# A change to a kernel

A Trainium2 kernel in Tile for eight cores. Each change is traced through the code before it is run; then its result is given, and at the end why.

## The inputs

From the reference program:

~~~python
kernel_name = 'mk_vit_tower_d1_tok_img512_r4_b5b8f3'
~~~

The reference program's inputs, by name, type and shape, before any split over the cores:

~~~text
x: bfloat16 [64, 112, 112, 3]
L0_tok_conv_w: bfloat16 [16, 16, 15, 128]
L0_tok_conv_b: bfloat16 [128]
L0_tok_gamma: bfloat16 [128]
L0_tok_beta: bfloat16 [128]
L0_tok_dense_w: bfloat16 [128, 128]
L0_tok_dense_b: bfloat16 [128]
L0_attn_gamma: bfloat16 [128]
L0_attn_w_qkv: bfloat16 [128, 1536]
L0_attn_w_out: bfloat16 [512, 128]
L0_ffn_Wg: bfloat16 [128, 8]
L0_ffn_W1: bfloat16 [8, 128, 512]
L0_ffn_b1: bfloat16 [8, 512]
L0_ffn_W2: bfloat16 [8, 512, 128]
L0_ffn_b2: bfloat16 [8, 128]
~~~

## The kernel

This version passes the check below.

~~~python
import numpy as np
import ml_dtypes
import concourse.tile as tile
from concourse import mybir
ACT = mybir.ActivationFunctionType
ALU = mybir.AluOpType
AX = mybir.AxisListType
E = mybir.EngineType
BF = mybir.dt.bfloat16
F32 = mybir.dt.float32
NIMG, GRID, D = 8, 7, 128
NT = GRID * GRID
TOK = NIMG * NT
NP = 4
PT = 2 * NT
W = 336
def input_shard_spec():
    return {"x": (("core_a", "core_b", "hbm"), None, None, None),
            "L0_tok_conv_w": (None, None, None, ("core_a", "core_b", "hbm"))}
def _bf(a):
    return np.asarray(a, dtype=np.float32).astype(ml_dtypes.bfloat16)
def _consts():
    pos = np.arange(NT, dtype=np.float64)
    inv = 1.0 / 10000.0 ** (np.arange(0, 64, 2, dtype=np.float64) / 64)
    fr = np.repeat(pos[:, None] * inv[None, :], 2, axis=-1)
    cos, sin = np.cos(fr).T, np.sin(fr).T
    cs = np.zeros((128, 2, 4, NT), np.float32)
    for h in range(2):
        cs[64 * h:64 * h + 64, 0] = cos[:, None, :]
        cs[64 * h:64 * h + 64, 1] = sin[:, None, :]
    mask = np.zeros((128, 1), np.float32)
    for H in range(2):
        for g in range(2):
            for r in range(32):
                q = r if H == 0 else 24 + r
                ok = (q % 7 != 0) if g == 0 else (q % 7 != 6)
                mask[64 * H + 32 * g + r, 0] = 1.0 if ok else 0.0
    onehot = np.zeros((64, 8, 64), np.float32)
    for h in range(8):
        onehot[h, h, :] = 1.0
    oh = np.zeros((128, 512), np.float32)
    oh[0:64] = onehot.reshape(64, 512)
    oh[64:128] = onehot.reshape(64, 512)
    return _bf(np.concatenate([np.eye(128), mask], axis=1)), _bf(np.concatenate([cs.reshape(128, -1), oh], axis=1))
def kernel(tc: tile.TileContext, ins: dict, outs: list) -> None:
    nc = tc.nc
    HT = 2 * PT
    pre = "L0_"
    x, conv_w = ins["x"], ins[pre + "tok_conv_w"]
    id_np, cs_np = _consts()
    id_d = nc.inline_tensor(id_np, name="c_id")
    cs_d = nc.inline_tensor(cs_np, name="c_cs")
    out = outs[0]
    with (
        tc.sbuf_pool(name="const", bufs=1) as cp,
        tc.sbuf_pool(name="work", bufs=2) as wp,
        tc.psum_pool(name="ps", bufs=1) as pp,
    ):
        turns = {"n": 0, "late": False}
        def mmt(shape, name, dt=F32, tag=None):
            if tag == "acc":
                return pp.tile(shape, dt, name=name, tag="acc", bufs=1)
            if tag == "r":
                return ep.tile(shape, dt, name=name, tag="r", bufs=4)
            if tag == "mm":
                return pp.tile(shape, dt, name=name, tag="mm", bufs=1)
            if tag == "mm2":
                return em.tile(shape, dt, name=name, tag="mm2", bufs=2)
            turns["n"] += 1
            if turns["late"] or turns["n"] % 3 == 0:
                return pp.tile(shape, dt, name=name, tag="mm", bufs=1)
            return mmt(shape, name, dt, tag="mm2")
        early = tc.psum_pool(name="ps_early", bufs=1)
        ep = early.__enter__()
        early2 = tc.psum_pool(name="ps_early2", bufs=1)
        em = early2.__enter__()
        def bank(shape, name, dt=F32):
            return ep.tile(shape, dt, name=name, tag="r", bufs=4)
        X = cp.tile([128, 10, W], BF, name="X")
        nc.vector.memset(X[0:32, 0, :], 0.0)
        nc.vector.memset(X[96:128, 0, :], 0.0)
        warm = cp.tile([128, 512], BF, name="warm")
        nc.vector.memset(warm[:], 0.0)
        tiny = cp.tile([1, 2], F32, name="tiny")
        wide = cp.tile([128, 9 * 128], BF, name="wide")
        nc.vector.memset(wide[:], 0.0)
        xq = x[:, :, :, :].rearrange("i h w c -> (i h) (w c)").rearrange("(q r) c -> q r c", r=16)
        idt = cp.tile([128, 129], BF, name="idt")
        nc.sync.dma_start(out=idt[:], in_=id_d[:, :])
        mask = idt[:, 128:129]
        wpk = cp.tile([128, 128], BF, name="wpk")
        nc.gpsimd.memset(wpk[:], 0.0)
        wall = cp.tile([128, 8, 128], BF, name="wall")
        for H in range(2):
            q0 = 24 * H
            nc.scalar.dma_start(out=X[64 * H:64 * H + 32, 1:9, :], in_=xq[q0:q0 + 32, 0:8, :])
            nc.sync.dma_start(out=X[64 * H + 32:64 * H + 64, 1:9, :], in_=xq[q0:q0 + 32, 8:16, :])
        wn = cp.tile([128, 2, 240], BF, name="wn")
        nc.scalar.dma_start(out=wn[:], in_=conv_w[:, :, :, :].rearrange("(h a) b c d -> (a b) h (c d)", h=2))
        nc.gpsimd.dma_start(out=X[64:96, 0, :], in_=xq[23:55, 15, :])
        nc.gpsimd.dma_start(out=X[32:64, 0, :], in_=xq[1:33, 0, :])
        nc.sync.dma_start(out=X[1:32, 0, :], in_=xq[0:31, 15, :])
        nc.sync.dma_start(out=X[96:127, 0, :], in_=xq[25:56, 0, :])
        XB = cp.tile([128, 7, 3, 32], BF, name="XB")
        nc.gpsimd.memset(XB[:], 0.0)
        cols = cp.tile([128, 4], BF, name="cols")
        cb_c, ga_c, be_c, gq_c = (cols[:, i:i + 1] for i in range(4))
        for i, n in enumerate(("tok_conv_b", "tok_gamma", "tok_beta")):
            nc.gpsimd.dma_start(out=cols[:, i:i + 1], in_=ins[pre + n][:].unsqueeze(1))
        dw = cp.tile([128, 128], BF, name="dw")
        nc.sync.dma_start(out=dw[:], in_=ins[pre + "tok_dense_w"][:, :])
        db = cp.tile([1, 128], BF, name="db")
        nc.sync.dma_start(out=db[:], in_=ins[pre + "tok_dense_b"][:].unsqueeze(0))
        b2 = cp.tile([8, 128], BF, name="b2")
        nc.sync.dma_start(out=b2[:], in_=ins[pre + "ffn_b2"][:, :])
        wq = cp.tile([128, 1536], BF, name="wq")
        csoh = cp.tile([128, 2 * HT + 512], BF, name="csoh")
        OH = csoh[:, 2 * HT:].rearrange("p (h m) -> p h m", h=8)
        w1n = cp.tile([128, 8, 512], BF, name="w1n")
        w1 = cp.tile([128, 8, 512], BF, name="w1")
        w1s = ins[pre + "ffn_W1"][:, :, :].rearrange("e d f -> d e f")
        wo = cp.tile([128, 4, 128], BF, name="wo")
        w2 = cp.tile([128, 8, 2, 256], BF, name="w2")
        w2s = ins[pre + "ffn_W2"][:, :, :].rearrange("e (h p k) d -> p e h (k d)", h=2, k=2)
        ident = idt[:, 0:128]
        sh = [ident] + [wide[:, 128 * i:128 * i + 128] for i in range(6)]
        bm = [wide[:, 768 + 32 * i:768 + 32 * i + 32] for i in range(4)]
        cen = wide[:, 896:1024]
        drop = wide[:, 1024:1152]
        def shifts():
            v = nc.vector
            i3 = ident.rearrange("p (a b) -> p a b", b=16)
            s3 = [None] + [t.rearrange("p (a b) -> p a b", b=16) for t in sh[1:]]
            v.tensor_copy(s3[1][:, :, 0:15], i3[:, :, 1:16])
            v.tensor_copy(s3[2][:, :, 1:16], i3[:, :, 0:15])
            v.tensor_copy(sh[3][:, 0:112], ident[:, 16:128])
            v.tensor_copy(sh[4][:, 16:128], ident[:, 0:112])
            v.tensor_copy(sh[5][:, 112:128], ident[:, 0:16])
            v.tensor_copy(sh[6][:, 0:16], ident[:, 112:128])
            v.tensor_copy(bm[0][:, 0:16], ident[:, 0:16])
            v.tensor_copy(bm[1][:, 0:16], ident[:, 112:128])
            v.tensor_copy(bm[2][:, 16:24], i3[:, :, 0])
            v.tensor_copy(bm[3][:, 24:32], i3[:, :, 15])
        def shifts2():
            v = nc.vector
            v.tensor_scalar(cen, ident, 1.0 / 128, None, op0=ALU.subtract)
            v.tensor_scalar(drop, ident, ident[:, 127:128], None, op0=ALU.subtract)
        ones = cp.tile([128, 128], BF, name="ones")
        twos = cp.tile([8, 128], BF, name="twos")
        mhalf = cp.tile([128, 2], F32, name="mhalf")
        wg = cp.tile([128, 8], BF, name="wg")
        xnT = [cp.tile([128, 212], BF, name=f"xnT{H}") for H in range(2)]
        qk = [cp.tile([128, 8, 212], BF, name=f"qk{H}") for H in range(2)]
        mx = [cp.tile([128, 128], BF, name=f"mx{p}") for p in range(NP)]
        wi = [cp.tile([PT, 2, 128], BF, name=f"wi{p}") for p in range(NP)]
        va = [cp.tile([128, 8, 65], BF, name=f"v{p}") for p in range(NP)]
        EX = [cp.tile([128, 2, 212], BF, name=f"ex{p}") for p in range(NP)]
        def pool_prep():
            nc.gpsimd.memset(mhalf[:], -0.5)
            nc.gpsimd.dma_start(out=cols[:, 3:4], in_=ins[pre + "attn_gamma"][:].unsqueeze(1))
            for H in range(2):
                nc.gpsimd.memset(xnT[H][:, HT:], 0.0)
                nc.gpsimd.memset(qk[H][:, :, HT:], 0.0)
            for p in range(NP):
                nc.gpsimd.memset(mx[p][:], 0.0)
                nc.gpsimd.memset(va[p][:, :, 64:65], 1.0)
                nc.gpsimd.memset(EX[p][:, :, HT:], 1.0)
                nc.gpsimd.memset(wi[p][:, :, 127:128], 1.0)
            nc.gpsimd.dma_start(out=wg[:], in_=ins[pre + "ffn_Wg"][:, :])
            nc.gpsimd.dma_start(
                out=w1[127:128].rearrange("p e f -> p (e f)"),
                in_=ins[pre + "ffn_b1"][:, :].rearrange("e f -> (e f)").unsqueeze(0))
        order = tc.manual_schedule(engines={E.PE, E.Activation, E.DVE, E.Pool, E.SP})
        order.__enter__()
        SP = {0: bank([128, 512], "ps_warm")}
        def spin(n):
            for i in range(n):
                nc.tensor.matmul(SP[0][:], lhsT=warm[:, 0:128], rhs=warm[:], start=True, stop=True)
        nc.scalar.activation(tiny[:], warm[0:1, 0:2], ACT.Exp)
        spin(9)
        maskf = cp.tile([128, 1], F32, name="maskf")
        nc.vector.tensor_copy(maskf[:], mask)
        shifts()
        shifts2()
        nc.gpsimd.memset(ones[:], 1.0)
        nc.gpsimd.memset(twos[:], 2.0)
        def chan(h, s):
            return wn[:, h, 48 * s:48 * s + 48]
        XJ = cp.tile([128, 7, 8, 48], BF, name="XJ")
        xm = X[:, 1:9, :].rearrange("p a (j e) -> p j a e", j=7)
        xj = X[:, 1:9, :].rearrange("p a (j b c) -> p a j b c", j=7, b=16)
        XT = cp.tile([128, 4, 7, 128], BF, name="XT")
        def turn(kt):
            rows = 128 if kt < 3 else 96
            tp = bank([128, 7, 128], "ps_xt", BF)
            for j in range(7):
                src = (XJ[:, j].rearrange("p a (b c) -> p (a b) c", c=3)[:, :, kt] if kt < 3
                       else XB[:, j].rearrange("p c b -> p (c b)"))
                nc.tensor.transpose(tp[0:rows, j, :], src, ident)
            if kt != 1:
                nc.vector.tensor_copy(XT[0:rows, kt], tp[0:rows])
            else:
                nc.scalar.copy(XT[0:rows, kt], tp[0:rows])
        for j0, j1 in ((0, 2), (2, 4), (4, 6), (6, 7)):
            nc.vector.tensor_copy(XJ[:, j0:j1], xm[:, j0:j1])
        nc.scalar.activation(XB[:, :, :, 0:16], X[:, 0, :].rearrange("p (j b c) -> p j c b", j=7, b=16),
                             ACT.Copy, scale=maskf[:, 0:1])
        for c in range(3):
            nc.scalar.copy(XB[:, 1:7, c, 16:24], xj[:, :, 0:6, 15, c].rearrange("p a j -> p j a"))
            nc.scalar.copy(XB[:, 0:6, c, 24:32], xj[:, :, 1:7, 0, c].rearrange("p a j -> p j a"))
        turn(0)
        psw = mmt([128, 2, 48], "ps_we")
        for h in range(2):
            mm = [(sh[s], chan(h, s)) for s in range(5)]
            mm.append((sh[5], chan(1, 3)) if h == 0 else (sh[6], chan(0, 4)))
            for i, (l, r) in enumerate(mm):
                nc.tensor.matmul(psw[:, h], lhsT=l, rhs=r, start=(i == 0), stop=(i == 5))
        ps = mmt([128, 2, 16], "ps_wb")
        for g in range(2):
            for c in range(3):
                o = ps[32 * c:32 * c + 32, g, :]
                mm = [(bm[0], chan(0, 3)) if g == 0 else (bm[1], chan(1, 4)),
                      (bm[2], chan(g, 1)), (bm[3], chan(g, 2))]
                for i, (l, r) in enumerate(mm):
                    nc.tensor.matmul(o, lhsT=l, rhs=r[:, 16 * c:16 * c + 16],
                                     start=(i == 0), stop=(i == 2), tile_position=(0, 32 * c))
        wk = wpk[:].rearrange("p (d g k) -> p g k d", g=2, k=4)
        nc.vector.tensor_copy(wk[:, :, 0:3], psw[:].rearrange("p g (c d) -> p g c d", c=3))
        nc.vector.tensor_copy(wk[0:96, :, 3], ps[0:96])
        nc.vector.memset(wq[0:1, 0:2], 0.0)
        nc.sync.dma_start(out=wq[:], in_=ins[pre + "attn_w_qkv"][:, :])
        nc.sync.dma_start(out=w1n[:, 0:4], in_=w1s[:, 0:4])
        nc.sync.dma_start(out=w1n[:, 4:8], in_=w1s[:, 4:8])
        nc.sync.dma_start(out=csoh[:], in_=cs_d[:, :])
        nc.sync.dma_start(out=wo[:], in_=ins[pre + "attn_w_out"][:, :].rearrange("(m p) d -> p m d", p=128))
        nc.sync.dma_start(out=w2[:, 0:4], in_=w2s[:, 0:4])
        nc.sync.dma_start(out=w2[:, 4:8], in_=w2s[:, 4:8])
        with tc.collective(replica_groups=[list(range(8))], shared_outs=[wall[:]], sems=1) as cc:
            (recv,) = cc.sems
            inc = cc.remote_dma_broadcast_einops(wall[:], wpk[:], remote_sem=recv, repeat="R p f -> S p R f")
            cc.wait_inc(recv, inc, acquire=[wall[:]])
        pool_prep()
        turn(1)
        turn(2)
        turn(3)
        spin(2)
        gd = cp.tile([128, 128], BF, name="gd")
        nc.vector.tensor_scalar(gd[:], dw[:], ga_c[:, 0:1], None, op0=ALU.mult)
        beb = cp.tile([128, 128], BF, name="beb")
        nc.vector.tensor_scalar(beb[:], ones[:], be_c[:, 0:1], None, op0=ALU.mult)
        gc = cp.tile([128, 129], BF, name="gc")
        nc.vector.memset(gc[:, 128:129], 1.0 / 128)
        biasB = cp.tile([128, 128], F32, name="biasB")
        wr = cp.tile([128, 512, 2], BF, name="wr")
        wrf = wr[:].rearrange("p i two -> p (i two)")
        wv2 = wq[:, 0:1024].rearrange("p (i two) -> p i two", two=2)
        wallf = wall[:].rearrange("p r f -> p (r f)")
        yT = cp.tile([128, TOK], BF, name="yT")
        ysq = cp.tile([128, TOK], BF, name="ysq")
        psy = [bank([128, 196], "ps_y") for H in range(2)]
        for H in range(2):
            for n, kt in enumerate((0, 1, 2, 4, 5, 6, 3, 7)):
                g, c = kt // 4, kt % 4
                a = 68 * H + 32 * g
                if c < 3:
                    l, r = wallf[:, kt::8], XT[:, c, :, a:a + 28]
                else:
                    l, r = wallf[0:96, kt::8], XT[0:96, 3, :, a:a + 28]
                nc.tensor.matmul(psy[H][:], lhsT=l, rhs=r.rearrange("p j q -> p q j"),
                                 start=(n == 0), stop=(n == 7))
            sl = slice(196 * H, 196 * H + 196)
            nc.vector.tensor_scalar(yT[:, sl], psy[H][:], cb_c[:, 0:1], None, op0=ALU.add)
            nc.vector.tensor_tensor(ysq[:, sl], yT[:, sl], yT[:, sl], op=ALU.mult)
            if H == 0:
                ps = pp.tile([128, 2, 128], F32, name="ps_gc", tag="acc", bufs=1)
                nc.tensor.matmul(ps[:, 0], lhsT=cen, rhs=gd[:], start=True, stop=True)
                nc.tensor.matmul(ps[:, 1], lhsT=beb[:], rhs=dw[:], start=True, stop=False)
                nc.tensor.matmul(ps[:, 1], lhsT=ones[0:1, :], rhs=db[:], start=False, stop=True)
                nc.vector.tensor_copy(gc[:, 0:128], ps[:, 0])
                nc.scalar.copy(biasB[:], ps[:, 1])
        SP[0] = pp.tile([128, 512], F32, name="ps_spin", tag="acc", bufs=1)
        res = cp.tile([PT, NP, 128], BF, name="res")
        def weights_w1(e):
            ps = bank([128, 512], "ps_w1")
            nc.tensor.matmul(ps[:], lhsT=drop, rhs=w1n[:, e], start=True, stop=True)
            nc.scalar.copy(w1[0:127, e], ps[0:127])
        def rsq(t, tag):
            n = t.shape[1]
            s = wp.tile([PT, n], F32, name="lns_" + tag)
            nc.gpsimd.tensor_tensor(s[:], t[:], mhalf[0:PT, 0:n], op=ALU.pow)
            return s
        H0, H1, WT, T = {}, {}, {}, {}
        def norm1(H):
            ps = mmt([128, 2, 132], "ps_h0")
            for j in range(2):
                ts = slice(PT * (2 * H + j), PT * (2 * H + j) + PT)
                nc.tensor.matmul(ps[0:PT, j, 0:129], lhsT=yT[:, ts], rhs=gc[:], start=True, stop=True)
                nc.tensor.matmul(ps[0:PT, j, 129:130], lhsT=ysq[:, ts], rhs=gc[:, 128:129], start=True, stop=True)
            st = wp.tile([PT, 2, 2], F32, name="st1")
            nc.vector.tensor_copy(st[:], ps[0:PT, :, 128:130])
            nv = wp.tile([PT, 2], F32, name="nv1")
            nc.vector.tensor_tensor(nv[:], st[:, :, 0], st[:, :, 0], op=ALU.mult)
            nc.vector.scalar_tensor_tensor(nv[:], st[:, :, 1], 1e-3, nv[:], op0=ALU.add, op1=ALU.subtract)
            T["n", H] = ps, rsq(nv, "a")
        def norm2(H):
            ps, s1 = T["n", H]
            h0 = wp.tile([PT, 2, 128], F32, name="h0")
            for j in range(2):
                nc.vector.scalar_tensor_tensor(h0[:, j], ps[0:PT, j, 0:128], s1[:, j:j + 1], biasB[0:PT, :],
                                               op0=ALU.mult, op1=ALU.add)
                H0[2 * H + j] = h0[:, j]
            T["n", H] = h0
        def norm2x():
            def dense(j):
                ps, s1 = T["n", 1]
                nc.vector.scalar_tensor_tensor(T["h", 1][:, j], ps[0:PT, j, 0:128], s1[:, j:j + 1], biasB[0:PT, :],
                                               op0=ALU.mult, op1=ALU.add)
            def bn(H, j):
                T["bs", H, j] = wp.tile([PT, 6], F32, name="bst_b", bufs=4)
                nc.vector.bn_stats(T["bs", H, j][:], T["h", H][:, j])
            def ag(H, j):
                nc.vector.bn_aggr(T["mv", H][:, j], T["bs", H, j][:])
            def t1(H):
                T["t", H] = wp.tile([PT, 2], F32, name="lnv_b")
                nc.vector.tensor_scalar(T["t", H][:], T["mv", H][:, :, 1], 1e-5, 1e-16 / 128,
                                        op0=ALU.add, op1=ALU.mult)
            def t2(H):
                t = T["t", H]
                nc.vector.tensor_tensor(t[:], t[:], T["mv", H][:, :, 1], op=ALU.max)
                T["n", H] = T["h", H], T["mv", H], rsq(t, "b")
            T["h", 0] = T["n", 0]
            T["h", 1] = wp.tile([PT, 2, 128], F32, name="h0")
            H0[2], H0[3] = (T["h", 1][:, j] for j in range(2))
            for H in range(2):
                T["mv", H] = wp.tile([PT, 2, 2], F32, name="bmv_b")
            bn(0, 0)
            bn(0, 1)
            ag(0, 0)
            dense(0)
            ag(0, 1)
            bn(1, 0)
            t1(0)
            dense(1)
            t2(0)
            ag(1, 0)
            bn(1, 1)
            ag(1, 1)
            t1(1)
            t2(1)
        def norm2b(H):
            h0 = T["n", H]
            mv = wp.tile([PT, 2, 2], F32, name="bmv_b")
            for j in range(2):
                bs = wp.tile([PT, 6], F32, name="bst_b")
                nc.vector.bn_stats(bs[:], h0[:, j])
                nc.vector.bn_aggr(mv[:, j], bs[:])
            t = wp.tile([PT, 2], F32, name="lnv_b")
            nc.vector.tensor_scalar(t[:], mv[:, :, 1], 1e-5, 1e-16 / 128, op0=ALU.add, op1=ALU.mult)
            nc.vector.tensor_tensor(t[:], t[:], mv[:, :, 1], op=ALU.max)
            T["n", H] = h0, mv, rsq(t, "b")
        def norm3(H):
            h0, mv, s2 = T["n", H]
            xn = wp.tile([PT, 2, 128], BF, name="xn")
            for j in range(2):
                nc.vector.tensor_scalar(xn[:, j], h0[:, j], mv[:, j, 0:1], s2[:, j:j + 1],
                                        op0=ALU.subtract, op1=ALU.mult)
            T["n", H] = xn
        def norm4(H):
            xn = T["n", H]
            tp = mmt([128, 2, PT], "ps_xn", BF)
            for j in range(2):
                nc.tensor.transpose(tp[:, j], xn[:, j], ident[0:PT, 0:PT])
            nc.vector.tensor_scalar(xnT[H][:, 0:HT], tp[:].rearrange("p j t -> p (j t)"), gq_c[:, 0:1], None,
                                    op0=ALU.mult)
        def project(H, m):
            ps = bank([128, 2 * HT], "ps_qk")
            for r in range(2):
                l = wq[:, 128 * m:128 * m + 128] if r == 0 else wrf[:, 128 * m:128 * m + 128]
                nc.tensor.matmul(ps[:, HT * r:HT * r + HT], lhsT=l, rhs=xnT[H][:, 0:HT], start=True, stop=True)
            src = ps
            if (H, m) != (0, 3):
                src = wp.tile([128, 2 * HT], BF, name="raw", bufs=5)
                nc.scalar.copy(src[:], ps[:])
            T["t", H, m] = src
        def turned(H, m):
            tm = wp.tile([128, 2, HT], BF, name="tm", bufs=6)
            nc.vector.tensor_tensor(tm[:].rearrange("p r t -> p (r t)"), T["t", H, m][:], csoh[:, 0:2 * HT],
                                    op=ALU.mult)
            T["t", H, m] = tm
            if m in (0, 4, 1, 5, 2):
                added(H, m, nc.gpsimd)
        def added(H, m, eng=nc.vector):
            tm = T["t", H, m]
            eng.tensor_tensor(qk[H][:, m, 0:HT], tm[:, 0], tm[:, 1], op=ALU.add)
        def values(p):
            H, j = p // 2, p % 2
            ps = bank([128, 512], "ps_v")
            for i in range(2):
                t0 = PT * j + NT * i
                nc.tensor.matmul(ps[64 * i:64 * i + 64, :], lhsT=xnT[H][:, t0:t0 + 64],
                                 rhs=wq[:, 1024:1536], start=True, stop=True, tile_position=(0, 64 * i))
            nc.scalar.copy(va[p][:, :, 0:64], ps[:].rearrange("p (h d) -> p h d", h=8))
        def scores(p):
            H, t0 = p // 2, PT * (p % 2)
            for r in range(2):
                ps = T["s", p, r] = (mmt if p < 2 else bank)([128, 4, NT], "ps_s")
                for m in range(4):
                    for i in range(2):
                        a = t0 + NT * i
                        q = qk[H][64 * r:64 * r + 64, m, a:a + 64]
                        k = qk[H][64 * r:64 * r + 64, 4 + m, a:a + NT]
                        nc.tensor.matmul(ps[64 * i:64 * i + 64, m, :], lhsT=q, rhs=k, start=True, stop=True,
                                         tile_position=(64 * r, 64 * i))
        def rowmax(p):
            for r in range(2):
                nc.vector.tensor_reduce(mx[p][:, 68 * r:68 * r + 4], T["s", p, r][:], axis=AX.X, op=ALU.max,
                                        negate=True)
        def maxima(p):
            tp = mmt([128, 128], "ps_mx", BF, tag="r" if p > 1 else None)
            nc.tensor.transpose(tp[:], mx[p][:], ident)
            mT = wp.tile([128, 128], BF, name="mT")
            if p < 2:
                nc.vector.tensor_copy(mT[:], tp[:])
            else:
                nc.scalar.copy(mT[:], tp[:])
            T["m", p] = mT
        def exps(p):
            H, t0, mT = p // 2, PT * (p % 2), T["m", p]
            for r in range(2):
                ps = mmt([128, 4, NT], "ps_st", tag=None if p < 2 else ("mm", "r")[r] if p == 3 else "mm2")
                for m in range(4):
                    for i in range(2):
                        a = t0 + NT * i
                        q = qk[H][64 * r:64 * r + 64, m, a:a + NT]
                        k = qk[H][64 * r:64 * r + 64, 4 + m, a:a + 64]
                        o = ps[64 * i:64 * i + 64, m, :]
                        nc.tensor.matmul(o, lhsT=k, rhs=q, start=True, stop=False, tile_position=(64 * r, 64 * i))
                        nc.tensor.matmul(o, lhsT=OH[64 * r:64 * r + 64, 4 * r + m, :],
                                         rhs=mT[64 * r:64 * r + 64, 64 * i:64 * i + NT],
                                         start=False, stop=True, tile_position=(64 * r, 64 * i))
                nc.scalar.activation(EX[p][:, r, 0:HT], ps[:].rearrange("p m t -> p (m t)"), ACT.Exp, scale=0.125)
        def attend1(p, fs=(0, 1)):
            ex = EX[p]
            if 0 in fs:
                rc = wp.tile([128, 2, 4], F32, name="rc")
                o = wp.tile([128, 8, 64], BF, name="o")
                T["o", p] = rc, o
            rc, o = T["o", p]
            pss = {}
            for f in fs:
                ps = pss[f] = mmt([128, 4, 65], "ps_o", tag=(None, "r", "acc", None)[p])
                for hh in range(4):
                    h = 4 * f + hh
                    m, r = h // 2, h % 2
                    for i in range(2):
                        kp = slice(64 * i, 64 * i + NT)
                        nc.tensor.matmul(ps[64 * i:64 * i + 64, hh, :], lhsT=ex[kp, r, NT * m:NT * m + 64],
                                         rhs=va[p][kp, h, :], start=True, stop=True, tile_position=(64 * i, 64 * i))
            T["ps_o", p] = pss
            if p != 1:
                attend1n(p, fs)
        def attend1n(p, fs):
            rc, o = T["o", p]
            pss = T["ps_o", p]
            for f in fs:
                nc.vector.reciprocal(rc[:, f], pss[f][:, :, 64])
            for f in fs:
                ps = pss[f]
                nc.vector.tensor_tensor(o[:, 4 * f:4 * f + 4], ps[:, :, 0:64],
                                        rc[:, f].unsqueeze(2).to_broadcast([128, 4, 64]), op=ALU.mult)
        def attend1a(p):
            attend1(p, (0,))
        def attend1b(p):
            attend1(p, (1,))
        def attend2(p):
            attend2t(p)
            attend2e(p)
        def attend2t(p):
            rc, o = T["o", p]
            tp = mmt([128, 4, 128], "ps_oT", BF, tag="mm" if p == 1 else None)
            for m in range(4):
                nc.tensor.transpose(tp[:, m], o[:, 2 * m:2 * m + 2].rearrange("p h d -> p (h d)"), ident)
            T["oT", p] = tp
        def attend2e(p):
            tp = T["oT", p]
            oT = wp.tile([128, 4, 2, NT], BF, name="oT")
            src = tp[:].rearrange("p m (i q) -> p m i q", i=2)[:, :, :, 0:NT]
            if p < 1:
                nc.scalar.copy(oT[:], src)
            else:
                nc.vector.tensor_copy(oT[:], src)
            T["o", p] = oT
        def attend3(p, fill=()):
            fill = iter(fill)
            def gap():
                for f in fill:
                    f()
                    break
            oT, h0 = T["o", p], H0[p]
            ps = mmt([128, 128], "ps_h1")
            for m in range(4):
                nc.tensor.matmul(ps[0:PT, :], lhsT=oT[:, m].rearrange("p i q -> p (i q)"), rhs=wo[:, m, :],
                                 start=(m == 0), stop=(m == 3))
            h1 = wp.tile([PT, 128], F32, name="h1", bufs=4)
            nc.vector.tensor_tensor(h1[:], ps[0:PT, :], h0, op=ALU.add)
            gap()
            T["o", p] = h1
            if p != 2:
                attend3b(p, gap)
        def attend3b(p, gap=lambda: None):
            h1 = T["o", p]
            mv = wp.tile([PT, 2], F32, name="bmv_c")
            bs = wp.tile([PT, 6], F32, name="bst_c")
            nc.vector.bn_stats(bs[:], h1[:])
            gap()
            nc.vector.bn_aggr(mv[:], bs[:])
            gap()
            t = wp.tile([PT, 1], F32, name="lnv_c")
            nc.vector.tensor_scalar(t[:], mv[:, 1:2], 1e-5, None, op0=ALU.add)
            T["o", p] = h1, mv, rsq(t, "c")
        def attend4(p):
            h1, mv, s3 = T["o", p]
            x2 = wp.tile([PT, 128], BF, name="x2", bufs=3)
            nc.vector.tensor_scalar(x2[:], h1[:], mv[:, 0:1], s3[:, 0:1], op0=ALU.subtract, op1=ALU.mult)
            T["o", p] = h1, x2
        def attend5(p):
            h1, x2 = T["o", p]
            tp = mmt([128, PT], "ps_x2", BF)
            nc.tensor.transpose(tp[:], x2[:], ident[0:PT, 0:PT])
            x2T = wp.tile([128, PT], BF, name="x2T")
            if p == 0:
                nc.scalar.copy(x2T[:], tp[:])
            else:
                nc.vector.tensor_copy(x2T[:], tp[:])
            T["o", p] = h1, x2, x2T
        def attend6(p):
            h1, x2, x2T = T["o", p]
            ps = mmt([128, 8], "ps_lg")
            nc.tensor.matmul(ps[0:PT, :], lhsT=x2T[:], rhs=wg[:], start=True, stop=True)
            m8 = wp.tile([PT, 8], F32, name="m8")
            nc.vector.max(m8[:], ps[0:PT, :])
            dd = wp.tile([PT, 1], F32, name="dd")
            nc.vector.tensor_tensor(dd[:], m8[:, 1:2], m8[:, 0:1], op=ALU.subtract)
            T["o", p] = h1, x2, dd
        def attend7(p):
            h1, x2, dd = T["o", p]
            th = wp.tile([PT, 1], F32, name="th")
            nc.scalar.activation(th[:], dd[:], ACT.Tanh, scale=0.5)
            T["o", p] = h1, x2, th
        def attend7b(p):
            h1, x2, th = T["o", p]
            pr = wp.tile([PT, 2], F32, name="pr")
            nc.vector.tensor_scalar(pr[:, 0:1], th[:], -0.5, 0.5, op0=ALU.mult, op1=ALU.add)
            nc.vector.tensor_scalar(pr[:, 1:2], th[:], 0.5, 0.5, op0=ALU.mult, op1=ALU.add)
            for i in range(2):
                nc.vector.tensor_scalar(wi[p][:, i, 0:127], x2[:, 0:127], pr[:, i:i + 1], None, op0=ALU.mult)
            H1[p] = h1
        def attend8(p):
            attend8t(p)
            attend8e(p)
        def attend8t(p):
            tp = mmt([128, 2, 128], "ps_wi", BF, tag="acc" if p == 0 else "mm")
            for i in range(2):
                nc.tensor.transpose(tp[:, i, 0:PT], wi[p][:, i, :], ident[0:PT, 0:PT])
            T["wT", p] = tp
        def attend8e(p):
            tp = T["wT", p]
            wT = wp.tile([128, 2, PT], BF, name="wT", bufs=4)
            nc.vector.tensor_copy(wT[:], tp[:, :, 0:PT])
            WT[p] = wT
        ACC = {}
        def ffn1(p, e):
            rhs = WT[p][:].rearrange("p i t -> p (i t)")
            if (8 * p + e) % 3 == 2:
                u = um.tile([128, 2, 512], F32, name="ps_u2", tag="u2", bufs=1)
            else:
                u = up.tile([128, 2, 512], F32, name="ps_u", tag="u", bufs=2)
            for s in range(4):
                hh, k = s // 2, s % 2
                nc.tensor.matmul(u[:, hh, 2 * PT * k:2 * PT * k + 2 * PT],
                                 lhsT=w1[:, e, 256 * hh + k:256 * hh + 256:2], rhs=rhs, start=True, stop=True)
            T["u", p, e] = u
        def gelu(p, e):
            u = T["u", p, e]
            g = wp.tile([128, 2, 2, 2, PT], BF, name="g", bufs=8)
            nc.scalar.activation(g[:].rearrange("p h k i t -> p h (k i t)"), u[:, :, 0:4 * PT], ACT.Gelu)
            T["g", p, e] = g
        def ffn1b(p, e):
            g = T["g", p, e]
            if (p, e) == (NP - 1, 7):
                T["g", p, e] = g, 2
                return
            gs = wp.tile([128, 2, 2, 1, PT], BF, name="gs", bufs=7)
            eng = nc.gpsimd if 8 * p + e in (1, 7, 9, 11, 17) else nc.vector
            gv = g[:].rearrange("p h k i t -> p (h k) i t")
            eng.tensor_tensor(gs[:].rearrange("p h k i t -> p (h k i) t"), gv[:, :, 0], gv[:, :, 1], op=ALU.add)
            T["g", p, e] = gs, 1
        def ffn2(p, e):
            last = p == NP - 1
            if e == 0:
                acc = ACC[p] = pp.tile([128, 128], F32, name="ps_acc", tag="acc", bufs=1)
                if last:
                    nc.tensor.matmul(acc[0:PT, :], lhsT=twos[:, 0:PT], rhs=b2[:], start=True, stop=False)
                else:
                    nc.tensor.matmul(acc[:, 0:PT], lhsT=b2[:], rhs=twos[:, 0:PT], start=True, stop=False)
            acc = ACC[p]
            g, n = T["g", p, e]
            for s in range(4):
                hh, k = s // 2, s % 2
                w = w2[:, e, hh, 128 * k:128 * k + 128]
                for i in range(n):
                    stop = e == 7 and s == 3 and i == n - 1
                    if last:
                        nc.tensor.matmul(acc[0:PT, :], lhsT=g[:, hh, k, i, :], rhs=w, start=False, stop=stop)
                    else:
                        nc.tensor.matmul(acc[:, 0:PT], lhsT=w, rhs=g[:, hh, k, i, :], start=False, stop=stop)
            if e == 7 and last:
                nc.vector.tensor_tensor(res[:, p, :], acc[0:PT, :], H1[p][:], op=ALU.add)
            elif e == 7:
                aT = wp.tile([128, PT], BF, name="aT")
                nc.vector.tensor_copy(aT[:], acc[:, 0:PT])
                T["a", p] = aT
        def ffn3(p):
            tp = mmt([128, 128], "ps_aT", BF)
            nc.tensor.transpose(tp[0:PT, :], T["a", p][:], ident)
            nc.vector.tensor_tensor(res[:, p, :], tp[0:PT, :], H1[p][:], op=ALU.add)
        def gather(p0, p1):
            n = p1 - p0
            every = cp.tile([PT, 8, n * 128], BF, name=f"every{p0}")
            with tc.collective(replica_groups=[list(range(8))], shared_outs=[every[:]], sems=1) as cc:
                (recv,) = cc.sems
                inc = cc.remote_dma_broadcast_einops(
                    every[:], res[:, p0:p1, :].rearrange("p c d -> p (c d)"), remote_sem=recv,
                    repeat="R p f -> S p R f")
                cc.wait_inc(recv, inc, acquire=[every[:]])
            o = out[:, :, :].rearrange("b n d -> (b n) d").rearrange("(r c p) d -> p r c d", p=PT, c=NP)
            for r in range(0, 8, 4):
                eng = nc.sync if r == 0 or p0 < 3 else nc.scalar
                for c in range(n):
                    eng.dma_start(out=o[:, r:r + 4, p0 + c, :], in_=every[:, r:r + 4, 128 * c:128 * c + 128])
        norm1(0)
        norm1(1)
        spin(1)
        nc.vector.tensor_scalar(wr[:, :, 0], wv2[:, :, 1], -1.0, None, op0=ALU.mult)
        nc.scalar.copy(wr[:, :, 1], wv2[:, :, 0])
        weights_w1(0)
        weights_w1(1)
        norm2(0)
        weights_w1(2)
        weights_w1(3)
        norm2x()
        weights_w1(4)
        weights_w1(5)
        weights_w1(6)
        weights_w1(7)
        norm3(0)
        norm4(0)
        norm3(1)
        seq = (0, 4, 1, 5, 2, 6, 3, 7)
        for n in range(8):
            project(0, seq[n])
            if n == 1:
                norm4(1)
            if n > 0:
                turned(0, seq[n - 1])
            if n == 7:
                added(0, 6)
        project(1, 0)
        turned(0, 7)
        added(0, 3)
        values(0)
        added(0, 7)
        project(1, 4)
        turned(1, 0)
        scores(0)
        rowmax(0)
        project(1, 1)
        turned(1, 4)
        project(1, 5)
        maxima(0)
        turned(1, 1)
        project(1, 2)
        turned(1, 5)
        exps(0)
        project(1, 6)
        turned(1, 2)
        attend1(0)
        project(1, 3)
        turned(1, 6)
        attend2(0)
        turned(1, 3)
        added(1, 6)
        project(1, 7)
        scores(1)
        rowmax(1)
        turned(1, 7)
        attend3(0, (lambda: added(1, 3), lambda: added(1, 7), lambda: maxima(1)))
        values(1)
        scores(2)
        scores(3)
        rowmax(2)
        attend4(0)
        exps(1)
        attend5(0)
        maxima(2)
        rowmax(3)
        values(2)
        attend6(0)
        maxima(3)
        attend7(0)
        exps(2)
        attend7b(0)
        attend1(1)
        exps(3)
        nc.scalar.activation(tiny[:], warm[0:1, 0:2], ACT.Gelu)
        attend8t(0)
        attend1n(1, (0,))
        attend8e(0)
        attend1n(1, (1,))
        values(3)
        early2.__exit__(None, None, None)
        early.__exit__(None, None, None)
        turns["late"] = True
        late = tc.psum_pool(name="ps_late", bufs=1)
        up = late.__enter__()
        late2 = tc.psum_pool(name="ps_late2", bufs=1)
        um = late2.__enter__()
        plan = {}
        stages = (attend1a, attend1b, attend2, attend3, attend3b, attend4, attend5, attend6, attend7, attend7b, attend8)
        for p, n, ds in ((1, 0, (None,) * 2 + (0.5, 1, None, 3, 4, 5, 7, 7, 7.5)),
                         (2, 0, (2, 4, 6, 7, 8, 10, 11, 12, 14, 14, 15)),
                         (3, 0, (9, 13, 14, 16, None, 19, 20, 21, 23, 23, 23.5))):
            for f, d in zip(stages, ds):
                if d is not None:
                    plan.setdefault(n + d, []).append((f, p))
        LAGB, LAG = 3, 6
        for n in range(32 + LAG):
            for f, p in plan.get(n, ()):
                f(p)
            if n < 32:
                ffn1(n // 8, n % 8)
            if 2 <= n < 34:
                gelu((n - 2) // 8, (n - 2) % 8)
            if LAGB <= n < 32 + LAGB:
                ffn1b((n - LAGB) // 8, (n - LAGB) % 8)
            for f, p in plan.get(n + 0.5, ()):
                f(p)
            if n >= LAG:
                q = n - LAG
                ffn2(q // 8, q % 8)
                if q in (11, 19, 24):
                    ffn3(q // 8 - 1)
                if q == 21:
                    gather(0, 2)
                if q == 24:
                    gather(2, 3)
        order.__exit__(None, None, None)
        gather(3, 4)
        late2.__exit__(None, None, None)
        late.__exit__(None, None, None)
~~~

## The check

Each version is built for the chip and then run in the instruction-level simulator with its race detector on. The run must end, and the outputs must be finite and agree with the reference within bounds. A version can fail by a data race, a semaphore race, a deadlock, NaN or inf, wrong values, a read of memory that it has not written, or a refusal by the build. The simulator fills memory that was never written with NaN and refuses most reads of bytes that still belong to an earlier tile. Tile gives a tile its slot at its first write; tiles of one tag take their slots in the order in which the code first writes them, while other ready work may be reordered; a deadlock over slots is found when the kernel is built.

## Change 1, to the kernel above

~~~diff
--- before.py
+++ after.py
@@ -686,6 +686,7 @@
         turned(1, 2)
         attend1(0)
         project(1, 3)
+        values(1)
         turned(1, 6)
         attend2(0)
         turned(1, 3)
@@ -695,7 +696,7 @@
         rowmax(1)
         turned(1, 7)
         attend3(0, (lambda: added(1, 3), lambda: added(1, 7), lambda: maxima(1)))
-        values(1)
+        values(2)
         scores(2)
         scores(3)
         rowmax(2)
@@ -704,7 +705,7 @@
         attend5(0)
         maxima(2)
         rowmax(3)
-        values(2)
+        values(3)
         attend6(0)
         maxima(3)
         attend7(0)
@@ -714,10 +715,8 @@
         exps(3)
         nc.scalar.activation(tiny[:], warm[0:1, 0:2], ACT.Gelu)
         attend8t(0)
-        attend1n(1, (0,))
+        attend1n(1, (0, 1))
         attend8e(0)
-        attend1n(1, (1,))
-        values(3)
         early2.__exit__(None, None, None)
         early.__exit__(None, None, None)
         turns["late"] = True
~~~

### Trace

1. Hunks in order.
   - Hunk 1 adds `values(1)` after `project(1, 3)`: one "r" PSUM tile (4 slots in `ep`), an ACT copy into `va[1]`.
   - Hunk 2 turns the old `values(1)` place into `values(2)`: same tag, writes `va[2]`, reads `xnT[1]`.
   - Hunk 3 turns the old `values(2)` place into `values(3)`: `va[3]`, `xnT[1]`.
   - Hunk 4 merges `attend1n(1, (0,))` and `attend1n(1, (1,))` into one call before `attend8e(0)`, and drops the late `values(3)`.

2. Is each p still produced exactly once? The calls are `values(0)` (untouched), then 1, 2, 3. Readers are `attend1(0)`, `attend1(1)`, and `attend1(2)`, `attend1(3)` in the plan loop. All four fills precede their reader in the code. Column 64 of each `va[p]` comes from the Pool memset in `pool_prep()`, far earlier.

3. Are the inputs ready at the earlier places? `values(1)` has H=0, j=1, so t0 is 98 and 147; the last slice is 147:211 of 212. Columns 0:196 come from `norm4(0)`, 196:212 from `nc.gpsimd.memset(xnT[H][:, HT:], 0.0)`. `values(2)` and `values(3)` read `xnT[1]`, written by `norm4(1)` inside the `n == 1` trip of the first projection loop. `wq` was loaded earlier still and has been used by every project. No unwritten bytes are read.

4. Can the "r" ring of 4 lock up under `manual_schedule`? The new first-write order from the middle is: P(1,5), P(1,2), P(1,6), P(1,3), V1, P(1,7), V2, S2a, S2b, S3a, S3b, M2, V3, M3, A1f0, A1f1, E3r1.
   - V1 needs P(1,5) released, by its ACT copy to `raw`, which comes before V1 in ACT order.
   - P(1,7) needs P(1,2), V2 needs P(1,6): ACT copies again, earlier.
   - S2a, S2b, S3a, S3b need P(1,3), V1, P(1,7), V2: four ACT copies, all coded before `scores(2)`.
   - M2 and V3 need S2a and S2b: `rowmax(2)` on DVE, coded before both.
   - M3 and A1f0 need S3a and S3b: `rowmax(3)`, coded before `values(3)`.
   - A1f1 needs M2: `nc.scalar.copy(mT[:], tp[:])` inside `maxima(2)`.
   - E3r1 needs V3: its ACT copy, coded before `attend6(0)`.
   Every releasing reader stands earlier in the code than the writer it frees, so no cycle closes here.

5. Could those readers themselves be held? The copy of P(1,3) into `raw` (5 slots) needs the raw tile of (1,4), read by `turned(1, 4)`, already coded. The M2 copy takes `mT` slot of p=0, last read by `exps(0)`; the M3 copy takes that of p=1, read by `exps(1)`. `rowmax(3)` writes only `mx[3]`. Each of these resolves backwards in code order.

6. Do the "mm"/"mm2" assignments shift? `values` uses `bank(...)`, which leaves `turns["n"]` alone, and no `mmt` call without a tag is moved. The alternation by three is identical.

7. Merged normalisation: `attend1n(1, (0, 1))` takes both reciprocals, `rc[:, 0]` and `rc[:, 1]`, then both products. `pss` holds keys 0 and 1 because `attend1(1)` uses the default `fs`. Both PSUM banks are fully written: two 64-partition halves, four heads, 65 columns. `rc` and `o` were allocated at `if 0 in fs`. The values match the split calls. One PSUM tensor input per `tensor_tensor` remains, the other operand being `rc` in SBUF, within the Trainium skill's PSUM rule.

8. Does DVE now wait on something behind it? `attend1n` needs the PE matmuls of `attend1(1)`, which precede `exps(3)` and `attend8t(0)`; these depend on nothing from `attend8e(0)`. The ffn's `WT[0]` simply arrives later on DVE.

9. Pool exits: the last `ep` tiles are M3, A1f0, A1f1 and E3r1, read by an ACT copy, DVE, DVE and an ACT Exp, all coded before the first `ffn1`. The exits come after `values(3)`, so no "r" tile is taken from a closed pool. `attend8t(0)` uses "acc"; its reader `attend8e(0)` still precedes the later "acc" tiles of `attend1a(2)`.

10. PSUM conflicts: the ACT copy of a values tile and its matmuls share a bank, but the dependency on that tile orders them, and its slot successor waits on release. Engines touching other tiles use other banks.

11. Weighing: nothing found alters a value, leaves bytes unwritten or closes a wait cycle. The riskiest new access is `values(3)` taking S2b's slot, closed by `rowmax(2)` coded before it. The forecast is a pass.

Verdict before the run: it passes the check (chance of passing: 95 in 100).

### Result

The version passed the check.

## Why change 1 passed

A near version deadlocked:

~~~text
concourse.bass_interp.DeadlockException: Deadlock detected!
Tile ps_wi_928 (needed by I-929, InstMatmult from kernel.py::564) is waiting for a slot of tag 'acc' of pool 'ps' (bufs=1); all of that tag's slots are held by ps_spin_363.
If the tiles on a line above must be live at the same time, raise bufs= for their tag or give some of them another tag.
Core 0, ins I-930, InstMatmult from kernel.py::564 deadlocked waiting for instruction I-929, InstMatmult from kernel.py::564 to start in instruction I-930
Core 0, ins I-931, InstMatmult from kernel.py::178 deadlocked waiting for instruction I-930, InstMatmult from kernel.py::564 to start in instruction I-931
[cut]
~~~

From that version to this one:

~~~diff
--- before.py
+++ after.py
@@ -716,5 +716,4 @@
         nc.scalar.activation(tiny[:], warm[0:1, 0:2], ACT.Gelu)
         attend8t(0)
-        spin(1)
         attend1n(1, (0, 1))
         attend8e(0)
~~~

The easiest break is the "acc" tag with its single slot. `SP[0] = pp.tile([128, 512], F32, name="ps_spin", tag="acc", bufs=1)` holds it until every access to `ps_spin` is done. The last access here is the `spin(1)` after `norm1(1)`, far ahead of `attend8t(0)`. So the slot is free when `ps_wi` is first written, and `attend8e(0)` frees it again for later "acc" tiles.

The near version adds one line, `spin(1)` right after `attend8t(0)`. That matmul writes the old `ps_spin`, so the tile stays live past the transposes. Its message says `ps_wi_928` waits while "all of that tag's slots are held by ps_spin_363". I-929 waits for the slot, I-930 for I-929, and I-931, likely the added spin matmul, for I-930. `tc.manual_schedule` lists `E.PE`, so the spin cannot pass the transposes. The rule, from the code and message: a tile's last access must precede the first write of the tile that takes its slot.

The "r" ring, with its moved values tiles, holds because each releasing read stands earlier in code. For instance `rowmax(2)` frees the score slot that `values(3)` takes.

On a chip. No chip run of this version is shown, and a pass in the simulator leaves that open.

The trace in hindsight. The forecast was right. Step 4 decided it: recounted with 4 slots, for each of its thirteen "r" tiles the releasing read of the tile four places earlier, as listed, comes first in code. Step 5's 5 `raw` slots do lead from (1,3) back to (1,4), and step 3's slice 147:211 fits 212. Step 9 checked only the later holders of "acc" and not the earlier one, `ps_spin`, which is where the near version failed; here the last spin precedes `attend8t(0)`, so the omission cost nothing. The pass settles the doubts over the "r" ring, the merged `attend1n(1, (0, 1))` and the pool exits in the simulator.

To carry over. When work is moved or a filler matmul added under a manual schedule, check for each single-slot PSUM tag that the old tile's last access, even a dummy write, precedes in code the first write of the next tile; for a ring, check that its slots are not all still held there, that is, that the releasing read of at least one of the tiles holding them comes earlier.
